# A change to a kernel

A Trainium2 kernel in raw Bass. Each change is traced through the code before it is run; then its result is given, and at the end why.

## The inputs

From the reference program:

~~~python
kernel_name = 'mk_seq_preln_d1_jaxref_r4_61c83c'
_drawn_inputs = setup_inputs
def setup_inputs(seed: int=0):
    np.random.seed(seed)
    _w = jnp.asarray
    def _L0_attn_setup():
        import jax, jax.numpy as jnp
        import numpy as np
        D_MODEL = 256
        N_HEADS = 16
        D_HEAD = D_MODEL // N_HEADS
        B, T = (2, 512)
        EPS = 1e-05
        key = jax.random.key(seed)
        ks = jax.random.split(key, 5)
        s = 1.0 / np.sqrt(D_MODEL)
        return {'x': jax.random.normal(ks[0], (B, T, D_MODEL), dtype=jnp.float32), 'W_q': jax.random.normal(ks[1], (D_MODEL, D_MODEL), dtype=jnp.float32) * s, 'W_k': jax.random.normal(ks[2], (D_MODEL, D_MODEL), dtype=jnp.float32) * s, 'W_v': jax.random.normal(ks[3], (D_MODEL, D_MODEL), dtype=jnp.float32) * s, 'W_o': jax.random.normal(ks[4], (D_MODEL, D_MODEL), dtype=jnp.float32) * s, 'gn_weight': jnp.ones((D_MODEL,), dtype=jnp.float32), 'gn_bias': jnp.zeros((D_MODEL,), dtype=jnp.float32)}
    _L0_attn_in = _L0_attn_setup()
    def _L0_ffn_setup():
        import jax, jax.numpy as jnp
        import numpy as np
        E = 8
        TOPK = 2
        PRIME = 11
        HASH_OFF = 7919
        N_SHARED = 1
        key = jax.random.key(seed)
        ks = jax.random.split(key, 8)
        B, T, C, Hs, Hr = (4, 2048, 256, 512, 256)
        sc = lambda k, shape, fan: jax.random.normal(k, shape, jnp.float32) * fan ** (-0.5)
        return {'x': jax.random.normal(ks[0], (B, T, C), jnp.float32), 't_emb': jax.random.normal(ks[1], (B, C), jnp.float32), 'sw1': sc(ks[2], (C, Hs), C), 'sb1': jnp.zeros((Hs,), jnp.float32), 'sw3': sc(ks[3], (C, Hs), C), 'sb3': jnp.zeros((Hs,), jnp.float32), 'sw2': sc(ks[4], (Hs, C), Hs), 'sb2': jnp.zeros((C,), jnp.float32), 'w1': sc(ks[5], (E, C, Hr), C), 'b1': jnp.zeros((E, Hr), jnp.float32), 'w2': sc(ks[6], (E, Hr, C), Hr), 'b2': jnp.zeros((E, C), jnp.float32)}
    _L0_ffn_in = _L0_ffn_setup()
    _d = {'L0_attn_x': _L0_attn_in['x'], 'L0_attn_W_q': _L0_attn_in['W_q'], 'L0_attn_W_k': _L0_attn_in['W_k'], 'L0_attn_W_v': _L0_attn_in['W_v'], 'L0_attn_W_o': _L0_attn_in['W_o'], 'L0_attn_gn_weight': _L0_attn_in['gn_weight'], 'L0_attn_gn_bias': _L0_attn_in['gn_bias'], 'L0_ffn_t_emb': _L0_ffn_in['t_emb'], 'L0_ffn_sw1': _L0_ffn_in['sw1'], 'L0_ffn_sb1': _L0_ffn_in['sb1'], 'L0_ffn_sw3': _L0_ffn_in['sw3'], 'L0_ffn_sb3': _L0_ffn_in['sb3'], 'L0_ffn_sw2': _L0_ffn_in['sw2'], 'L0_ffn_sb2': _L0_ffn_in['sb2'], 'L0_ffn_w1': _L0_ffn_in['w1'], 'L0_ffn_b1': _L0_ffn_in['b1'], 'L0_ffn_w2': _L0_ffn_in['w2'], 'L0_ffn_b2': _L0_ffn_in['b2']}
    _x0 = _d['L0_attn_x']
    _d['L0_attn_x'] = jax.random.normal(jax.random.fold_in(jax.random.key(seed), 1), (4, 1024, 256), dtype=_x0.dtype)
    del _x0
    return _d
def setup_inputs(seed=0):
    import zlib
    import numpy as np
    out = dict(_drawn_inputs(seed))
    spreads = {'L0_attn_gn_weight': (1.0, 0.2),
     'L0_attn_gn_bias': (0.0, 0.1),
     'L0_ffn_sb1': (0.0, 0.375),
     'L0_ffn_sb3': (0.0, 0.393),
     'L0_ffn_sb2': (0.0, 0.1),
     'L0_ffn_b1': (0.0, 0.503),
     'L0_ffn_b2': (0.0, 0.341)}
    factors = {}
    for name, (base, spread) in spreads.items():
        noise = np.random.default_rng([zlib.crc32(name.encode()), seed]).standard_normal(out[name].shape)
        drawn = base * np.exp(spread * noise) if base else spread * noise
        out[name] = jnp.asarray(drawn.astype(out[name].dtype))
    for name, factor in factors.items():
        out[name] = (out[name] * factor).astype(out[name].dtype)
    return out
~~~

## The kernel

This version passes the check below. Parts that the changes do not touch are left out, as marked.

~~~python
from contextlib import ExitStack
import concourse.bass as bass
from concourse import mybir
F32 = mybir.dt.float32
F32R = mybir.dt.float32r
ALU = mybir.AluOpType
ACT = mybir.ActivationFunctionType
P = 128
NBATCH, T, D = 4, 1024, 256
CB = D // P
NH, DH = 16, 16
EPS = 1e-5
SUPER = 256
NSUP = T // SUPER
PARTS = NBATCH * NSUP
TILES = SUPER // P
CH = 64
CPS = SUPER // CH
CPB = T // CH
GROUPS = NH * DH // P
PAIRS = 4
NE = 8
HS, HR = 512, 256
MS, MR = HS // P, HR // P
HALF = T // 2
WARM_UP = (5, 2)
ORDER = [NE - 1] + list(range(NE - 1))
MASK_COLS = dict(ident=(0, P), blockmask=(P, 2 * P), headmean=(2 * P, 3 * P), causal=(3 * P, 3 * P + CH),
                  parity=(3 * P + CH, 3 * P + CH + 2), fade=(3 * P + CH + 2, 3 * P + CH + 4))
MASK_W = 3 * P + CH + 4
class SplitWeight:
    def __init__(self, nc, ctx, name, shape, lo_first=False):
        if not lo_first:
            self.hi = ctx.enter_context(nc.sbuf_tensor(name + "_hi", shape, F32R))
        with nc.sbuf_tensor(name + "_raw", shape, F32) as self.raw:
            pass
        self.lo = ctx.enter_context(nc.sbuf_tensor(name + "_lo", shape, F32R))
        if lo_first:
            self.hi = ctx.enter_context(nc.sbuf_tensor(name + "_hi", shape, F32R))
    def flat(self, part, first=0, end=None):
        a = part[:, first:end]
        return a.rearrange("p a b -> p (a b)") if len(a.shape) == 3 else a.rearrange("p a b c -> p (a b c)")
def moe_retention(nc, xa, xs, wattn, gnw, gnb, sw1, sw3, sw2, w1, w2, sb1, sb3, b1, sb2, b2, decay, masks, out):
    x1_dram = nc.dram_tensor("x1_scratch", [NBATCH, P, NE * D], F32).ap()
    last = NBATCH - 1
    with ExitStack() as ctx:
        def sem(name):
            return ctx.enter_context(nc.semaphore(name))
        banks = [ctx.enter_context(nc.psum_tensor(f"bank{i}", [P, 512], F32)) for i in range(8)]
        p_bank, y_bank = banks[0:4], banks[4]
        a_bank, b_bank, c_bank = banks[5:8]
# ... lines 52 to 55 left out
        def sb(name, shape, dt=F32, stack=ctx):
            return stack.enter_context(nc.sbuf_tensor(name, shape, dt))
# ... lines 58 to 84 left out
        with ExitStack() as phase1:
            def sb_1(name, shape, dt=F32):
                return sb(name, shape, dt, phase1)
# ... lines 88 to 98 left out
            pm = [sb_1(f"pm{p}", [P, CPS * GROUPS, CH]) for p in range(PAIRS)]
            yhi, ylo = [None] * 2, [None] * 2
            for i in range(2):
                yhi[i] = sb_1(f"yhi{i}", [P, GROUPS, T], F32R)
                if i:
                    with nc.sbuf_tensor("slot_scratch", [P, 2, D], F32) as slot_scratch:
                        pass
                ylo[i] = sb_1(f"ylo{i}", [P, GROUPS, T], F32R)
            wo_raw = sb_1("wo_raw", [P, CB, D])
            wo_hi = sb_1("wo_hi", [P, CB, D], F32R)
            wo_lo = sb_1("wo_lo", [P, CB, D], F32R)
# ... lines 110 to 123 left out
        elo = [sb(f"elo{i}", [P, MR, 2 * P], F32R) for i in range(4)]
        def const(name):
            return msk[:, slice(*MASK_COLS[name])]
        def expert_buffer(e):
            return 3 if e == NE - 1 else e % 3
        ident, headmean, causal, parity, fade = (const(n) for n in ("ident", "headmean", "causal", "parity", "fade"))
        x_landed = [sem(f"x_landed{i}") for i in range(NSUP)]
# ... lines 131 to 133 left out
        whi_ready, wlo_ready, v_cleared, kexp_cleared, half_set = (
            sem(n) for n in ("whi_ready", "wlo_ready", "v_cleared", "kexp_cleared", "half_set"))
        dve_passed, pool_passed = sem("dve_passed"), sem("pool_passed")
        ln_stats, ln_aggr, ln_var, ln_rstd, xn_ready = (sem(n) for n in ("ln_stats", "ln_aggr", "ln_var", "ln_rstd", "xn_ready"))
        t_done, xhi_ready, xlo_ready = sem("t_done"), sem("xhi_ready"), sem("xlo_ready")
        q_done, k_done, v_done, kt_done = (sem(n) for n in ("q_done", "k_done", "v_done", "kt_done"))
        qT_ready, kT_ready, keo_ready, v_copied, kexp_copied = (
            sem(n) for n in ("qT_ready", "kT_ready", "keo_ready", "v_copied", "kexp_copied"))
        sc_done, pm_ready, y_done, yhi_ready, ylo_ready, y_stats = (
            sem(n) for n in ("sc_done", "pm_ready", "y_done", "yhi_ready", "ylo_ready", "y_stats"))
        s_done, s_first, s_ready, s_carried = (sem(n) for n in ("s_done", "s_first", "s_ready", "s_carried"))
# ... lines 145 to 170 left out
            def load_x(h):
                if h >= NSUP:
                    sp.wait_ge(t_done, h - NSUP + 1)
                sp.dma_start(xin[h % NSUP][:], xa[h]).then_inc(x_landed[h % NSUP], 16)
            def load_ffn(i):
                w, at = ffn_piece(i)
                src = (sw1, sw3, w1, w1, w1, w1, sw2, w2, w2, w2, w2)[i]
                sp.dma_start(w.raw[:, at], src[:, at]).then_inc(ffn_landed[i], 16)
            def store_x1(b):
                sp.wait_ge(x1_ready, (b + 1) * 4)
                sp.dma_start(x1_dram[b], xres[:]).then_inc(x1_stored, 16)
            def next_xres(b):
                if b:
                    sp.wait_ge(x1_stored, b * 16)
                sp.dma_start(xres[:], xs[b]).then_inc(xres_landed, 16)
# ... lines 186 to 242 left out
        def _(pe):
            def split_product(o, w, x, first=True, last=True):
                n = len(w)
                for c in range(n):
                    for j, (l, r) in enumerate(((0, 0), (1, 0), (0, 1))):
                        mm = nc.tensor.matmul(o, w[c][l], x[c][r], start=first and c == 0 and j == 0,
                                              stop=last and c == n - 1 and j == 2)
                return mm
            def transpose_x(h):
                pe.wait_ge(xn_ready, h + 1)
                if h:
                    pe.wait_ge(v_copied, h)
                for c in range(CB):
                    for t in range(TILES):
                        mm = nc.tensor.transpose(a_bank[:, c * SUPER + t * P:c * SUPER + (t + 1) * P],
                                                 xin[h % NSUP][:, t, c * P:(c + 1) * P], ident)
                mm.then_inc(t_done, 1)
            def project_v(h):
                pe.wait_ge(xlo_ready, h + 1)
                if h == 0:
                    pe.wait_ge(wlo_ready, 1)
                for t in range(TILES):
                    w = [(xhi[:, c, t * P:(t + 1) * P], xlo[:, c, t * P:(t + 1) * P]) for c in range(CB)]
                    mm = split_product(a_bank[:, t * D:(t + 1) * D], w, [(wqkv_split.hi[:, 2, c, :], wqkv_split.lo[:, 2, c, :]) for c in range(CB)])
                mm.then_inc(v_done, 1)
            def project_channels(bank, i, done):
                x = [(xhi[:, c, :], xlo[:, c, :]) for c in range(CB)]
                for g in range(GROUPS):
                    w = [(wqkv_split.hi[:, i, c, g * P:(g + 1) * P], wqkv_split.lo[:, i, c, g * P:(g + 1) * P]) for c in range(CB)]
                    mm = split_product(bank[:, g * SUPER:(g + 1) * SUPER], w, x)
                mm.then_inc(done, 1)
            def project_k(h):
                if h == 0:
                    pe.wait_ge(wlo_ready, 2)
                else:
                    pe.wait_ge(kexp_copied, h)
                project_channels(c_bank, 1, k_done)
            def project_q(h):
                if h == 0:
                    pe.wait_ge(wlo_ready, 3)
                else:
                    pe.wait_ge(s_ready, h)
                project_channels(b_bank, 0, q_done)
            def k_by_tokens(h):
                pe.wait_ge(kT_ready, h + 1)
                for t in range(TILES):
                    for g in range(GROUPS):
                        o = (t * GROUPS + g) * P
                        mm = nc.tensor.transpose(c_bank[:, o:o + P], kT[:, g, t * P:(t + 1) * P], ident)
                mm.then_inc(kt_done, 1)
            def scores(h):
                pe.wait_ge(keo_ready, h + 1)
                pe.wait_ge(qT_ready, h + 1)
                b, s = h // NSUP, h % NSUP
                if b and s == 1:
                    pe.wait_ge(gn_ve, b)
                elif b and s == 2:
                    pe.wait_ge(ob_copied, b)
                elif b and s == 3:
                    pe.wait_ge(x1_ready, (b - 1) * 4 + 2)
                elif b > 1:
                    pe.wait_ge(x1_ready, (b - 1) * 4)
                for c in range(CPS):
                    for g in range(GROUPS):
                        o = (c * GROUPS + g) * CH
                        for p in range(PAIRS):
                            at = slice(32 * p, 32 * p + 32)
                            mm = nc.tensor.matmul(p_bank[p][:, o:o + CH], keo[at, c, g, :, :],
                                                  qT[h % 2][at, g, c * CH:(c + 1) * CH], start=True, stop=True)
                mm.then_inc(sc_done, 1)
            def state_sums(h):
                pe.wait_ge(kexp_copied, h + 1)
                pe.wait_ge(v_copied, h + 1)
                pe.wait_ge(qT_ready, h + 1)
                for c in range(CPS):
                    n = 2 - c % 2
                    for g in range(GROUPS):
                        o = (g * CPS + c) * 32
                        for p in range(PAIRS):
                            r = g * PAIRS + p
                            mm = nc.tensor.matmul(b_bank[32 * p:32 * p + 32, o:o + n * 32].rearrange("p (n e) -> p n e", n=n),
                                                  kexp[:, c, r, :], vexp[h % 2][:, c, r, :].unsqueeze(1).broadcast_to([P, n, 32]),
                                                  start=(c == 0 and g == 0), stop=True, skip_group_check=True)
                mm.then_inc(s_done, 1)
            def from_state(h):
                pe.wait_ge(s_ready, h + 1)
                if h:
                    pe.wait_ge(y_stats, h)
                first = 0 if h % NSUP else 1
                for c in range(first, CPS):
                    for g in range(GROUPS):
                        o = g * SUPER + c * CH
                        for p in range(PAIRS):
                            at = slice(32 * p, 32 * p + 32)
                            nc.tensor.matmul(y_bank[at, o:o + CH], state[h % 2][at, g, c, :], qT[h % 2][at, g, c * CH:(c + 1) * CH],
                                             start=(c == first and g == 0), stop=False, skip_group_check=True)
            def from_scores(h):
                pe.wait_ge(pm_ready, (h + 1) * PAIRS)
                for c in range(CPS):
                    for g in range(GROUPS):
                        o = g * SUPER + c * CH
                        for p in range(PAIRS):
                            mm = nc.tensor.matmul(y_bank[32 * p:32 * p + 32, o:o + CH], vexp[h % 2][:, c, g * PAIRS + p, :],
                                                  pm[p][:, c * GROUPS + g, :], start=False, stop=True, skip_group_check=True)
                mm.then_inc(y_done, 1)
            def head_means(b, bank):
                pe.wait_ge(gn_aggr, b + 1)
                nc.tensor.matmul(bank[:, 0:GROUPS], headmean, y_mv[:, :, 0], start=True, stop=True).then_inc(gn_mean, 1)
            def head_vars(b, bank):
                pe.wait_ge(gn_e, b + 1)
                nc.tensor.matmul(bank[:, 8:8 + GROUPS], headmean, y_e[:], start=True, stop=True).then_inc(gn_var, 1)
            def output_bias(b, bank):
                pe.wait_ge(bb_ready, b + 1)
                for c in range(CB):
                    mm = nc.tensor.matmul(bank[:, 0:D], y_bb[:, c, :], wo_raw[:, c, :], start=(c == 0), stop=(c == CB - 1))
                mm.then_inc(ob_done, 1)
            def output(b, j, bank):
                if j == 0:
                    pe.wait_ge(ylo_ready, (b + 1) * NSUP)
                    pe.wait_ge(wolo_ready, b + 1)
                for i in range(2):
                    hi, lo = (y[b % 2][:].rearrange("p g (n s) -> p g s n", s=NE) for y in (yhi, ylo))
                    w = [(hi[:, c, 2 * j + i], lo[:, c, 2 * j + i]) for c in range(CB)]
                    mm = split_product(bank[:, i * D:(i + 1) * D], w, [(wo_hi[:, c, :], wo_lo[:, c, :]) for c in range(CB)])
                mm.then_inc(o_done, 1)
            def step(h):
                b, s = h // NSUP, h % NSUP
                if h + 1 < PARTS:
                    project_v(h + 1)
                    if b and s == 0:
                        pe.wait_ge(pm_ready, h * PAIRS + 1)
                        head_means(b - 1, p_bank[0])
                    project_k(h + 1)
                    project_q(h + 1)
                    k_by_tokens(h + 1)
                    if b and s == 0:
                        head_vars(b - 1, p_bank[0])
                    if h + 2 < PARTS:
                        transpose_x(h + 2)
                else:
                    transpose_x2(0, 0)
                    pe.wait_ge(s_ready, PARTS)
                    transpose_x2(0, 1)
                if b and s == 1:
                    pe.wait_ge(pm_ready, h * PAIRS + 2)
                    output_bias(b - 1, p_bank[1])
                if b and s >= 2:
                    for j in range(2 * (s - 2), 2 * (s - 2) + 2):
                        pe.wait_ge(pm_ready, h * PAIRS + (j + 1))
                        output(b - 1, j, p_bank[j])
                if h + 1 == PARTS:
                    transpose_x2(0, 2)
                    transpose_x2(0, 3)
                from_state(h)
                from_scores(h)
                if h + 1 < PARTS:
                    scores(h + 1)
                    state_sums(h + 1)
            def transpose_x2(b, j):
                half, c = j // CB, j % CB
                if j == 0 and not (isinstance(b, int) and b == 0):
                    pe.wait_ge(gelu_ready, b * NE)
                if c == 0:
                    pe.wait_ge(xn2_ready, b * 2 + (half + 1))
                for t in range(4):
                    mm = nc.tensor.transpose(t2_bank[j][:, t * P:(t + 1) * P],
                                             xl[:, 4 * half + t, c * P:(c + 1) * P], ident)
                mm.then_inc(t2_done, 1)
            def shared(b, i, between=None):
                half, m = i // MS, i % MS
# ... lines 413 to 453 left out
            def experts(b, more):
# ... lines 455 to 464 left out
                slot(b, NE - 1)
            pe.wait_ge(v_cleared, 1)
            zeros = vexp[0][:].rearrange("p c h e -> p (c h e)")
            def warm_up(n):
                for _ in range(n):
                    nc.tensor.matmul(c_bank[:, 0:2 * P], zeros[:, 0:P], zeros[:, 0:2 * P], start=True, stop=True)
            warm_up(WARM_UP[0])
            pe.wait_ge(msk_landed, 16)
            transpose_x(0)
            warm_up(WARM_UP[1])
            project_v(0)
            project_k(0)
            project_q(0)
            k_by_tokens(0)
            transpose_x(1)
            scores(0)
            state_sums(0)
            for h in range(PARTS):
                step(h)
            pe.wait_ge(c2_landed, 48)
# ... lines 485 to 505 left out
        def _(act):
            def high_x(h):
                act.wait_ge(t_done, h + 1)
                nc.scalar.activation(xhi[:].rearrange("p c t -> p (c t)"), a_bank[:], ACT.Copy).then_inc(xhi_ready, 1)
            def by_heads(dst, bank):
                src = bank[:].rearrange("p (t r h e) -> p t r h e", t=TILES, h=2, e=DH)
                dst = dst[:].rearrange("p (t f) r (h e) -> p t f r h e", f=2, h=2)
                for f in range(2):
                    for h2 in range(2):
                        cp = nc.scalar.activation(dst[64 * h2:64 * h2 + 64, :, f, :, h2, :],
                                                  src[64 * f:64 * f + 64, :, :, h2, :], ACT.Copy)
                return cp
            def copy_v(h):
                act.wait_ge(v_done, h + 1)
                by_heads(vexp[h % 2], a_bank).then_inc(v_copied, 1)
            def copy_k(h):
                act.wait_ge(kt_done, h + 1)
                by_heads(kexp, c_bank).then_inc(kexp_copied, 1)
            def spread_k(h):
                act.wait_ge(kT_ready, h + 1)
                for odd in range(2):
                    cp = nc.scalar.activation(keo[:, :, :, odd, :], kT[:].rearrange("p g (c j) -> p c g j", c=CPS), ACT.Copy,
                                              scale=parity[:, odd:odd + 1])
                cp.then_inc(keo_ready, 1)
            def high_y(h):
                b, s = h // NSUP, h % NSUP
                act.wait_ge(y_done, h + 1)
                if b > 1:
                    act.wait_ge(o_done, (b - 1) * 4)
                nc.scalar.activation(yhi[b % 2][:, :, s * SUPER:(s + 1) * SUPER], y_bank[:].rearrange("p (g i) -> p g i", g=GROUPS),
                                     ACT.Copy).then_inc(yhi_ready, 1)
            def high_wo(b):
                act.wait_ge(gn_a, b + 1)
                if b == 0:
                    act.wait_ge(w_landed[3], 16)
                if b:
                    act.wait_ge(o_done, b * 4)
                for c in range(CB):
                    hi = nc.scalar.activation(wo_hi[:, c, :], wo_raw[:, c, :], ACT.Copy, scale=y_a[:, c:c + 1])
                hi.then_inc(wohi_ready, 1)
            def copy_bias(b, bank):
                act.wait_ge(ob_done, b + 1)
                nc.scalar.activation(o_bias[:], bank[:, 0:D], ACT.Copy).then_inc(ob_copied, 1)
            def high_ffn(i):
                w, at = ffn_piece(i)
                act.wait_ge(ffn_landed[i], 16)
                if i >= 6:
                    nc.scalar.activation(w.raw[:, at], w.raw[:, at], ACT.Copy, scale=0.5 if i == 6 else 0.25).then_inc(ffn_scaled, 1)
                    act.wait_ge(ffn_scaled, i - 5)
                nc.scalar.activation(w.hi[:, at], w.raw[:, at], ACT.Copy).then_inc(ffn_hi, 1)
            def step(h):
                b, s = h // NSUP, h % NSUP
                if b and s == 1:
                    high_wo(b - 1)
                if h + 1 < PARTS:
                    copy_v(h + 1)
                    spread_k(h + 1)
                    copy_k(h + 1)
                    if h + 2 < PARTS:
                        high_x(h + 2)
                else:
                    for j in range(4):
                        high_x2(0, j)
                if b and s == 1:
                    copy_bias(b - 1, p_bank[1])
                high_y(h)
                if h < 11:
                    high_ffn(h)
            def high_x2(b, j):
                half, c = j // CB, j % CB
                act.wait_ge(t2_done, b * 4 + (j + 1))
                cp = nc.scalar.activation(x2hi[:, c, half * HALF:(half + 1) * HALF], t2_bank[j][:], ACT.Copy)
                if half == 0:
                    cp = nc.scalar.activation(x2hi[:, c, T:T + P], t2_bank[j][:, 0:P], ACT.Copy)
                cp.then_inc(x2hi_ready, 1)
# ... lines 581 to 586 left out
            def high_gate(b, i):
                act.wait_ge(gf_ready, b * 8 + (i + 1))
                nc.scalar.activation(ghi[i // MS][:, i % MS, :], gf[i % 3][:], ACT.Copy).then_inc(ghi_ready, 1)
            def experts(b, more):
                for q in range(NE):
# ... lines 592 to 600 left out
                    ge.then_inc(gelu_ready, 1)
                    act.wait_ge(gelu_ready, b * NE + (q + 1))
                    nc.scalar.activation(ehi[expert_buffer(e)][:], hf[q % 2][:], ACT.Copy).then_inc(ehi_ready, 1)
                    if q == 1:
                        high_gate(b, 2 * MS - 1)
                if more:
                    for j in range(4):
                        high_x2(b + 1, j)
            for i in (2, 1, 0):
                act.dma_start(wqkv_split.raw[:, i], wattn[:, i]).then_inc(w_landed[i], 16)
            for i in (2, 1, 0):
                act.wait_ge(w_landed[i], 16)
                nc.scalar.activation(wqkv_split.hi[:, i], wqkv_split.raw[:, i], ACT.Copy).then_inc(whi_ready, 1)
                if i == 1:
                    high_x(0)
            act.wait_ge(v_cleared, 2)
            act.wait_ge(kexp_cleared, 1)
            copy_v(0)
            act.wait_ge(msk_landed, 16)
            spread_k(0)
            copy_k(0)
            high_x(1)
            for h in range(PARTS):
                step(h)
# ... lines 625 to 645 left out
        def _(dve):
            def passed(s, value):
                dve.wait_ge(s, value)
                dve.sem_inc(dve_passed, 1)
            def ln_sums(h):
                x = xin[h % NSUP]
                dve.wait_ge(x_landed[h % NSUP], (h // NSUP + 1) * 16)
                for t in range(TILES):
                    st = nc.vector.bn_stats(ln_st[:, t, :], x[:, t, :])
                st.then_inc(ln_stats, 1)
                passed(ln_stats, h + 1)
                for t in range(TILES):
                    ag = nc.vector.bn_aggr(ln_mv[:, t, :], ln_st[:, t, :])
                ag.then_inc(ln_aggr, 1)
                dve.wait_ge(ln_aggr, h + 1)
                nc.vector.tensor_scalar(ln_ve[:], ln_mv[:, :, 1], EPS, None, ALU.add).then_inc(ln_var, 1)
            def ln_apply(h):
                x = xin[h % NSUP]
                dve.wait_ge(ln_rstd, h + 1)
                for t in range(TILES):
                    ts = nc.vector.tensor_scalar(x[:, t, :], x[:, t, :], ln_mv[:, t, 0:1], ln_r[:, t:t + 1], ALU.subtract, ALU.mult)
                ts.then_inc(xn_ready, 1)
            def low_x(h):
                dve.wait_ge(xhi_ready, h + 1)
                nc.vector.tensor_tensor(xlo[:].rearrange("p c t -> p (c t)"), a_bank[:],
                                        xhi[:].rearrange("p c t -> p (c t)").bitcast(F32), ALU.subtract).then_inc(xlo_ready, 1)
            def decay_k(h):
                dve.wait_ge(k_done, h + 1)
                nc.vector.tensor_tensor(kT[:], c_bank[:].rearrange("p (g t) -> p g t", g=GROUPS), dec[:, 1],
                                        ALU.mult).then_inc(kT_ready, 1)
            def decay_q(h):
                dve.wait_ge(q_done, h + 1)
                nc.vector.tensor_tensor(qT[h % 2][:], b_bank[:].rearrange("p (g t) -> p g t", g=GROUPS), dec[:, 0],
                                        ALU.mult).then_inc(qT_ready, 1)
            def mask_scores(h):
                dve.wait_ge(sc_done, h + 1)
                for p in range(PAIRS):
                    nc.vector.tensor_tensor(pm[p][:], p_bank[p][:].rearrange("p (a i) -> p a i", i=CH),
                                            causal.unsqueeze(1).broadcast_to([P, CPS * GROUPS, CH]), ALU.mult).then_inc(pm_ready, 1)
            def add_state(h):
                b, s = h // NSUP, h % NSUP
                now, then = state[h % 2], state[(h + 1) % 2]
                dve.wait_ge(s_done, h + 1)
                sums = b_bank[:, 0:GROUPS * CPS * 32].rearrange("p (g c e) -> p g c e", g=GROUPS, c=CPS)
                if s == 0:
                    nc.vector.tensor_copy(now[:, :, 1:3, :], sums[:, :, 0:2, :]).then_inc(s_first, 1)
                else:
                    dve.wait_ge(s_carried, b * (NSUP - 1) + s)
                    nc.vector.tensor_tensor(now[:, :, 1:3, :], sums[:, :, 0:2, :],
                                            now[:, :, 0, :].unsqueeze(2).broadcast_to([P, GROUPS, 2, 32]), ALU.add).then_inc(s_first, 1)
                dve.wait_ge(s_first, h + 1)
                nc.vector.tensor_tensor(now[:, :, 3:5, :], sums[:, :, 2:4, :],
                                        now[:, :, 2, :].unsqueeze(2).broadcast_to([P, GROUPS, 2, 32]), ALU.add).then_inc(s_ready, 1)
                if s < NSUP - 1:
                    dve.wait_ge(s_ready, h + 1)
                    for g in range(GROUPS):
                        ts = nc.vector.tensor_scalar(then[:, g, 0, :], now[:, g, CPS, :], fade[:, g:g + 1], None, ALU.mult)
                    ts.then_inc(s_carried, 1)
            def low_y(h):
                b, s = h // NSUP, h % NSUP
                at = slice(s * SUPER, (s + 1) * SUPER)
                if h == NSUP:
                    dve.wait_ge(bias_ready, 2)
                dve.wait_ge(yhi_ready, h + 1)
                nc.vector.tensor_tensor(ylo[b % 2][:, :, at], y_bank[:].rearrange("p (g i) -> p g i", g=GROUPS),
                                        yhi[b % 2][:, :, at].bitcast(F32), ALU.subtract).then_inc(ylo_ready, 1)
            def y_sums(h):
                for g in range(GROUPS):
                    st = nc.vector.bn_stats(y_st[:, g, h % NSUP, :], y_bank[:, g * SUPER:(g + 1) * SUPER])
                st.then_inc(y_stats, 1)
            def gn_channels(b):
                passed(y_stats, (b + 1) * NSUP)
                for g in range(GROUPS):
                    ag = nc.vector.bn_aggr(y_mv[:, g, :], y_st[:, g, :, :].rearrange("p s k -> p (s k)"))
                ag.then_inc(gn_aggr, 1)
            def gn_spread(b, bank):
                dve.wait_ge(gn_mean, b + 1)
                nc.vector.tensor_copy(y_mh[:], bank[:, 0:GROUPS])
                nc.vector.tensor_tensor(y_d[:], bank[:, 0:GROUPS], y_mv[:, :, 0], ALU.subtract).then_inc(gn_dev, 1)
                dve.wait_ge(gn_dev, b + 1)
                nc.vector.tensor_tensor(y_dd[:], y_d[:], y_d[:], ALU.mult).then_inc(gn_sq, 1)
                dve.wait_ge(gn_sq, b + 1)
                nc.vector.tensor_tensor(y_e[:], y_dd[:], y_mv[:, :, 1], ALU.add).then_inc(gn_e, 1)
            def gn_eps(b, bank):
                dve.wait_ge(gn_var, b + 1)
                nc.vector.tensor_scalar(y_ve[:], bank[:, 8:8 + GROUPS], EPS, None, ALU.add).then_inc(gn_ve, 1)
            def gn_affine(b):
                dve.wait_ge(gn_rstd, b + 1)
                nc.vector.tensor_tensor(y_a[:], y_r[:], gn_w[:], ALU.mult).then_inc(gn_a, 1)
                dve.wait_ge(gn_a, b + 1)
                nc.vector.tensor_tensor(y_ma[:], y_mh[:], y_a[:], ALU.mult).then_inc(gn_ma, 1)
                dve.wait_ge(gn_ma, b + 1)
                nc.vector.tensor_tensor(y_b[:], gn_b[:], y_ma[:], ALU.subtract).then_inc(gn_ready, 1)
            def low_wo(b):
                dve.wait_ge(wohi_ready, b + 1)
                if b:
                    dve.wait_ge(o_done, b * 4)
                for c in range(CB):
                    lo = nc.vector.scalar_tensor_tensor(wo_lo[:, c, :], wo_raw[:, c, :], y_a[:, c:c + 1], wo_hi[:, c, :].bitcast(F32),
                                                        ALU.mult, ALU.subtract)
                lo.then_inc(wolo_ready, 1)
            def residual(b, j, bank):
                dve.wait_ge(xres_biased, b * 4 + (j + 1))
                dve.wait_ge(o_done, b * 4 + (j + 1))
                part = xres[:, 2 * j:2 * j + 2, :].rearrange("p s d -> p (s d)")
                nc.vector.tensor_tensor(part, bank[:], part, ALU.add).then_inc(x1_ready, 1)
            def slot_bias_means(half):
                at = slice(4 * half, 4 * half + 4)
                if half == 0:
                    dve.wait_ge(bias_part, NE + 1)
                nc.vector.scalar_tensor_tensor(slot_bias[:, at, :], slot_bias[:, at, :], 0.25, sbias.unsqueeze(1).broadcast_to([P, 4, D]),
                                               ALU.mult, ALU.add).then_inc(bias_ready, 1)
            def step(h):
                b, s = h // NSUP, h % NSUP
                mask_scores(h)
                add_state(h)
                if h + 1 < PARTS:
                    decay_k(h + 1)
                    if b and s == 0:
                        gn_spread(b - 1, p_bank[0])
                    if h + 2 < PARTS:
                        ln_apply(h + 2)
                    else:
                        ln2_sums(0, 0)
                    decay_q(h + 1)
                    if b and s == 0:
                        gn_eps(b - 1, p_bank[0])
                else:
                    ln2_apply(0, 1)
                    low_x2(0, 0)
                    low_x2(0, 1)
                if h + 3 < PARTS:
                    ln_sums(h + 3)
                if h + 2 < PARTS:
                    low_x(h + 2)
                elif h + 2 == PARTS:
                    ln2_apply(0, 0)
                    ln2_sums(0, 1)
                if b and s == 0:
                    gn_affine(b - 1)
                if b and s == 1:
                    low_wo(b - 1)
                if b and s >= 2:
                    for j in range(2 * (s - 2), 2 * (s - 2) + 2):
                        residual(b - 1, j, p_bank[j])
                if h + 1 == PARTS:
                    low_x2(0, 2)
                    low_x2(0, 3)
                low_y(h)
                y_sums(h)
                if s == NSUP - 1:
                    gn_channels(b)
                if h in (2, 3):
                    slot_bias_means(h - 2)
            def ln2_sums(b, half):
                if half == 0:
                    dve.wait_ge(xl_landed, (b + 1) * 16)
                for t in range(4):
                    bs = nc.vector.bn_stats(ln2_st[:, t, :], xl[:, 4 * half + t, :])
                bs.then_inc(ln2_stats, 1)
                passed(ln2_stats, b * 2 + (half + 1))
                for t in range(4):
                    ag = nc.vector.bn_aggr(ln2_mv[:, t, :], ln2_st[:, t, :])
                ag.then_inc(ln2_aggr, 1)
                dve.wait_ge(ln2_aggr, b * 2 + (half + 1))
                nc.vector.tensor_scalar(ln2_ve[:], ln2_mv[:, :, 1], EPS, None, ALU.add).then_inc(ln2_var, 1)
            def ln2_apply(b, half):
                dve.wait_ge(ln2_rstd, b * 2 + (half + 1))
                for t in range(4):
                    ts = nc.vector.tensor_scalar(xl[:, 4 * half + t, :], xl[:, 4 * half + t, :], ln2_mv[:, t, 0:1], ln2_r[:, t:t + 1],
                                                 ALU.subtract, ALU.mult)
                ts.then_inc(xn2_ready, 1)
            def low_x2(b, j):
                half, c = j // CB, j % CB
                dve.wait_ge(x2hi_ready, b * 4 + (j + 1))
                at = slice(half * HALF, (half + 1) * HALF)
                tt = nc.vector.tensor_tensor(x2lo[:, c, at], t2_bank[j][:], x2hi[:, c, at].bitcast(F32), ALU.subtract)
                if half == 0:
                    tt = nc.vector.tensor_tensor(x2lo[:, c, T:T + P], t2_bank[j][:, 0:P], x2hi[:, c, T:T + P].bitcast(F32),
                                                 ALU.subtract)
                tt.then_inc(x2lo_ready, 1)
# ... lines 827 to 839 left out
            def low_expert(b, q):
                k = expert_buffer(ORDER[q])
                dve.wait_ge(ehi_ready, b * NE + (q + 1))
                nc.vector.tensor_tensor(elo[k][:], hf[q % 2][:], ehi[k][:].bitcast(F32), ALU.subtract).then_inc(elo_ready, 1)
# ... lines 844 to 864 left out
            for i in range(2):
                nc.vector.memset(vexp[i][:], 0.0).then_inc(v_cleared, 1)
            ln_sums(0)
            ln_apply(0)
            ln_sums(1)
            def low_w(i):
                lo, raw, hi = (w[:, 2 - i] for w in (wqkv_split.lo, wqkv_split.raw, wqkv_split.hi))
                dve.wait_ge(whi_ready, i + 1)
                nc.vector.tensor_tensor(lo, raw, hi.bitcast(F32), ALU.subtract).then_inc(wlo_ready, 1)
            low_w(0)
            low_w(1)
# ... lines 876 to 881 left out
            decay_q(0)
            ln_sums(2)
            low_x(1)
            dve.wait_ge(gn_landed, 32)
            for h in range(PARTS):
                step(h)
            gn_spread(last, c_bank)
# ... lines 889 to 912 left out
            def passed(s, value):
                pool.wait_ge(s, value)
                pool.sem_inc(pool_passed, 1)
            def ln_power(h):
                pool.wait_ge(ln_var, h + 1)
                nc.gpsimd.tensor_tensor(ln_r[:], ln_ve[:], minus_half[:, 0:TILES], ALU.pow).then_inc(ln_rstd, 1)
            def gn_power(b):
                pool.wait_ge(gn_ve, b + 1)
                nc.gpsimd.tensor_tensor(y_r[:], y_ve[:], minus_half[:, 0:GROUPS], ALU.pow).then_inc(gn_rstd, 1)
# ... lines 922 to 936 left out
            def step(h):
                b, s = h // NSUP, h % NSUP
                if b and s == 0:
                    gn_power(b - 1)
                if b and s == 1:
                    spread_bias(b - 1)
                if h + 3 < PARTS:
                    ln_power(h + 3)
                if h == 1:
                    slot_bias_sums()
                if h + 2 == PARTS:
                    ln2_power(0, 0)
                    ln2_power(0, 1)
                if b and s == 1:
                    bias_xres(b - 1)
                if h < 11:
                    low_ffn(h)
            def ln2_power(b, half):
                pool.wait_ge(ln2_var, b * 2 + (half + 1))
                nc.gpsimd.tensor_tensor(ln2_r[:], ln2_ve[:], minus_half[:], ALU.pow).then_inc(ln2_rstd, 1)
# ... lines 957 to 984 left out
def constants():
# ... lines 986 to 997 left out
    masks[:, slice(*MASK_COLS["causal"])] = np.tile(time[None, :] >= time[:, None], (2, 1))
# ... lines 999 to 1001 left out
def kernel(**inputs):
# ... lines 1003 to 1007 left out
    def by_partition(w):
        return w.reshape(-1, P, w.shape[-1]).transpose(1, 0, 2)
# ... lines 1010 to 1033 left out
    args = {k: nc.dram_tensor(k, v.shape, mybir.dt.from_np(v.dtype), kind="ExternalInput").ap() for k, v in arrays.items()}
    out = nc.dram_tensor("out", [NBATCH, P, NE * D], F32, kind="ExternalOutput").ap()
# ... lines 1036 to 1040 left out
~~~

## The check

Each version is built for the chip and then run in the instruction-level simulator with its race detector on. The run must end, and the outputs must be finite and agree with the reference within bounds. A version can fail by a data race, a semaphore race, a deadlock, NaN or inf, wrong values, a read of memory that it has not written, or a refusal by the build. The simulator fills memory that was never written with NaN and refuses most reads of bytes that still belong to an earlier tile.

## Change 1, to the kernel above

~~~diff
--- before.py
+++ after.py
@@ -99,11 +99,11 @@
             pm = [sb_1(f"pm{p}", [P, CPS * GROUPS, CH]) for p in range(PAIRS)]
             yhi, ylo = [None] * 2, [None] * 2
             for i in range(2):
-                yhi[i] = sb_1(f"yhi{i}", [P, GROUPS, T], F32R)
+                yhi[i] = sb_1(f"yhi{i}", [P, GROUPS, NE, P], F32R)
                 if i:
                     with nc.sbuf_tensor("slot_scratch", [P, 2, D], F32) as slot_scratch:
                         pass
-                ylo[i] = sb_1(f"ylo{i}", [P, GROUPS, T], F32R)
+                ylo[i] = sb_1(f"ylo{i}", [P, GROUPS, NE, P], F32R)
             wo_raw = sb_1("wo_raw", [P, CB, D])
             wo_hi = sb_1("wo_hi", [P, CB, D], F32R)
             wo_lo = sb_1("wo_lo", [P, CB, D], F32R)
@@ -124,6 +124,8 @@
         elo = [sb(f"elo{i}", [P, MR, 2 * P], F32R) for i in range(4)]
         def const(name):
             return msk[:, slice(*MASK_COLS[name])]
+        def slots_of_y():
+            return y_bank[:].rearrange("p (g n s) -> p g s n", g=GROUPS, s=NE)
         def expert_buffer(e):
             return 3 if e == NE - 1 else e % 3
         ident, headmean, causal, parity, fade = (const(n) for n in ("ident", "headmean", "causal", "parity", "fade"))
@@ -251,16 +253,17 @@
             def transpose_x(h):
                 pe.wait_ge(xn_ready, h + 1)
                 if h:
-                    pe.wait_ge(v_copied, h)
+                    pe.wait_ge(qT_ready, h)
                 for c in range(CB):
                     for t in range(TILES):
-                        mm = nc.tensor.transpose(a_bank[:, c * SUPER + t * P:c * SUPER + (t + 1) * P],
+                        mm = nc.tensor.transpose(b_bank[:, c * SUPER + t * P:c * SUPER + (t + 1) * P],
                                                  xin[h % NSUP][:, t, c * P:(c + 1) * P], ident)
                 mm.then_inc(t_done, 1)
             def project_v(h):
-                pe.wait_ge(xlo_ready, h + 1)
                 if h == 0:
-                    pe.wait_ge(wlo_ready, 1)
+                    pe.wait_ge(wlo_ready, 3)
+                else:
+                    pe.wait_ge(s_ready, h)
                 for t in range(TILES):
                     w = [(xhi[:, c, t * P:(t + 1) * P], xlo[:, c, t * P:(t + 1) * P]) for c in range(CB)]
                     mm = split_product(a_bank[:, t * D:(t + 1) * D], w, [(wqkv_split.hi[:, 2, c, :], wqkv_split.lo[:, 2, c, :]) for c in range(CB)])
@@ -272,16 +275,15 @@
                     mm = split_product(bank[:, g * SUPER:(g + 1) * SUPER], w, x)
                 mm.then_inc(done, 1)
             def project_k(h):
+                pe.wait_ge(xlo_ready, h + 1)
                 if h == 0:
-                    pe.wait_ge(wlo_ready, 2)
+                    pe.wait_ge(wlo_ready, 1)
                 else:
                     pe.wait_ge(kexp_copied, h)
                 project_channels(c_bank, 1, k_done)
             def project_q(h):
                 if h == 0:
-                    pe.wait_ge(wlo_ready, 3)
-                else:
-                    pe.wait_ge(s_ready, h)
+                    pe.wait_ge(wlo_ready, 2)
                 project_channels(b_bank, 0, q_done)
             def k_by_tokens(h):
                 pe.wait_ge(kT_ready, h + 1)
@@ -313,14 +315,13 @@
             def state_sums(h):
                 pe.wait_ge(kexp_copied, h + 1)
                 pe.wait_ge(v_copied, h + 1)
-                pe.wait_ge(qT_ready, h + 1)
                 for c in range(CPS):
                     n = 2 - c % 2
                     for g in range(GROUPS):
                         o = (g * CPS + c) * 32
                         for p in range(PAIRS):
                             r = g * PAIRS + p
-                            mm = nc.tensor.matmul(b_bank[32 * p:32 * p + 32, o:o + n * 32].rearrange("p (n e) -> p n e", n=n),
+                            mm = nc.tensor.matmul(a_bank[32 * p:32 * p + 32, o:o + n * 32].rearrange("p (n e) -> p n e", n=n),
                                                   kexp[:, c, r, :], vexp[h % 2][:, c, r, :].unsqueeze(1).broadcast_to([P, n, 32]),
                                                   start=(c == 0 and g == 0), stop=True, skip_group_check=True)
                 mm.then_inc(s_done, 1)
@@ -361,28 +362,27 @@
                     pe.wait_ge(ylo_ready, (b + 1) * NSUP)
                     pe.wait_ge(wolo_ready, b + 1)
                 for i in range(2):
-                    hi, lo = (y[b % 2][:].rearrange("p g (n s) -> p g s n", s=NE) for y in (yhi, ylo))
-                    w = [(hi[:, c, 2 * j + i], lo[:, c, 2 * j + i]) for c in range(CB)]
+                    w = [(yhi[b % 2][:, c, 2 * j + i, :], ylo[b % 2][:, c, 2 * j + i, :]) for c in range(CB)]
                     mm = split_product(bank[:, i * D:(i + 1) * D], w, [(wo_hi[:, c, :], wo_lo[:, c, :]) for c in range(CB)])
                 mm.then_inc(o_done, 1)
             def step(h):
                 b, s = h // NSUP, h % NSUP
                 if h + 1 < PARTS:
-                    project_v(h + 1)
-                    if b and s == 0:
-                        pe.wait_ge(pm_ready, h * PAIRS + 1)
-                        head_means(b - 1, p_bank[0])
                     project_k(h + 1)
+                state_sums(h)
+                if b and s == 0:
+                    pe.wait_ge(pm_ready, h * PAIRS + 1)
+                    head_means(b - 1, p_bank[0])
+                if h + 1 < PARTS:
                     project_q(h + 1)
+                from_state(h)
+                if h + 1 < PARTS:
                     k_by_tokens(h + 1)
-                    if b and s == 0:
-                        head_vars(b - 1, p_bank[0])
-                    if h + 2 < PARTS:
-                        transpose_x(h + 2)
                 else:
                     transpose_x2(0, 0)
-                    pe.wait_ge(s_ready, PARTS)
                     transpose_x2(0, 1)
+                if b and s == 0:
+                    head_vars(b - 1, p_bank[0])
                 if b and s == 1:
                     pe.wait_ge(pm_ready, h * PAIRS + 2)
                     output_bias(b - 1, p_bank[1])
@@ -393,11 +393,12 @@
                 if h + 1 == PARTS:
                     transpose_x2(0, 2)
                     transpose_x2(0, 3)
-                from_state(h)
                 from_scores(h)
                 if h + 1 < PARTS:
+                    project_v(h + 1)
+                    if h + 2 < PARTS:
+                        transpose_x(h + 2)
                     scores(h + 1)
-                    state_sums(h + 1)
             def transpose_x2(b, j):
                 half, c = j // CB, j % CB
                 if j == 0 and not (isinstance(b, int) and b == 0):
@@ -472,13 +473,12 @@
             pe.wait_ge(msk_landed, 16)
             transpose_x(0)
             warm_up(WARM_UP[1])
-            project_v(0)
             project_k(0)
             project_q(0)
+            project_v(0)
             k_by_tokens(0)
             transpose_x(1)
             scores(0)
-            state_sums(0)
             for h in range(PARTS):
                 step(h)
             pe.wait_ge(c2_landed, 48)
@@ -506,7 +506,7 @@
         def _(act):
             def high_x(h):
                 act.wait_ge(t_done, h + 1)
-                nc.scalar.activation(xhi[:].rearrange("p c t -> p (c t)"), a_bank[:], ACT.Copy).then_inc(xhi_ready, 1)
+                nc.scalar.activation(xhi[:].rearrange("p c t -> p (c t)"), b_bank[:], ACT.Copy).then_inc(xhi_ready, 1)
             def by_heads(dst, bank):
                 src = bank[:].rearrange("p (t r h e) -> p t r h e", t=TILES, h=2, e=DH)
                 dst = dst[:].rearrange("p (t f) r (h e) -> p t f r h e", f=2, h=2)
@@ -532,8 +532,8 @@
                 act.wait_ge(y_done, h + 1)
                 if b > 1:
                     act.wait_ge(o_done, (b - 1) * 4)
-                nc.scalar.activation(yhi[b % 2][:, :, s * SUPER:(s + 1) * SUPER], y_bank[:].rearrange("p (g i) -> p g i", g=GROUPS),
-                                     ACT.Copy).then_inc(yhi_ready, 1)
+                n = SUPER // NE
+                nc.scalar.activation(yhi[b % 2][:, :, :, s * n:(s + 1) * n], slots_of_y(), ACT.Copy).then_inc(yhi_ready, 1)
             def high_wo(b):
                 act.wait_ge(gn_a, b + 1)
                 if b == 0:
@@ -558,17 +558,18 @@
                 if b and s == 1:
                     high_wo(b - 1)
                 if h + 1 < PARTS:
-                    copy_v(h + 1)
                     spread_k(h + 1)
                     copy_k(h + 1)
-                    if h + 2 < PARTS:
-                        high_x(h + 2)
                 else:
                     for j in range(4):
                         high_x2(0, j)
                 if b and s == 1:
                     copy_bias(b - 1, p_bank[1])
                 high_y(h)
+                if h + 2 < PARTS:
+                    high_x(h + 2)
+                if h + 1 < PARTS:
+                    copy_v(h + 1)
                 if h < 11:
                     high_ffn(h)
             def high_x2(b, j):
@@ -606,18 +607,18 @@
                 if more:
                     for j in range(4):
                         high_x2(b + 1, j)
-            for i in (2, 1, 0):
+            for i in (1, 0, 2):
                 act.dma_start(wqkv_split.raw[:, i], wattn[:, i]).then_inc(w_landed[i], 16)
-            for i in (2, 1, 0):
+            for i in (1, 0, 2):
                 act.wait_ge(w_landed[i], 16)
                 nc.scalar.activation(wqkv_split.hi[:, i], wqkv_split.raw[:, i], ACT.Copy).then_inc(whi_ready, 1)
-                if i == 1:
+                if i == 0:
                     high_x(0)
-            act.wait_ge(v_cleared, 2)
-            act.wait_ge(kexp_cleared, 1)
-            copy_v(0)
             act.wait_ge(msk_landed, 16)
             spread_k(0)
+            act.wait_ge(v_cleared, 2)
+            copy_v(0)
+            act.wait_ge(kexp_cleared, 1)
             copy_k(0)
             high_x(1)
             for h in range(PARTS):
@@ -667,7 +668,7 @@
                 ts.then_inc(xn_ready, 1)
             def low_x(h):
                 dve.wait_ge(xhi_ready, h + 1)
-                nc.vector.tensor_tensor(xlo[:].rearrange("p c t -> p (c t)"), a_bank[:],
+                nc.vector.tensor_tensor(xlo[:].rearrange("p c t -> p (c t)"), b_bank[:],
                                         xhi[:].rearrange("p c t -> p (c t)").bitcast(F32), ALU.subtract).then_inc(xlo_ready, 1)
             def decay_k(h):
                 dve.wait_ge(k_done, h + 1)
@@ -686,7 +687,7 @@
                 b, s = h // NSUP, h % NSUP
                 now, then = state[h % 2], state[(h + 1) % 2]
                 dve.wait_ge(s_done, h + 1)
-                sums = b_bank[:, 0:GROUPS * CPS * 32].rearrange("p (g c e) -> p g c e", g=GROUPS, c=CPS)
+                sums = a_bank[:, 0:GROUPS * CPS * 32].rearrange("p (g c e) -> p g c e", g=GROUPS, c=CPS)
                 if s == 0:
                     nc.vector.tensor_copy(now[:, :, 1:3, :], sums[:, :, 0:2, :]).then_inc(s_first, 1)
                 else:
@@ -703,12 +704,12 @@
                     ts.then_inc(s_carried, 1)
             def low_y(h):
                 b, s = h // NSUP, h % NSUP
-                at = slice(s * SUPER, (s + 1) * SUPER)
+                at = slice(s * (SUPER // NE), (s + 1) * (SUPER // NE))
                 if h == NSUP:
                     dve.wait_ge(bias_ready, 2)
                 dve.wait_ge(yhi_ready, h + 1)
-                nc.vector.tensor_tensor(ylo[b % 2][:, :, at], y_bank[:].rearrange("p (g i) -> p g i", g=GROUPS),
-                                        yhi[b % 2][:, :, at].bitcast(F32), ALU.subtract).then_inc(ylo_ready, 1)
+                nc.vector.tensor_tensor(ylo[b % 2][:, :, :, at], slots_of_y(), yhi[b % 2][:, :, :, at].bitcast(F32),
+                                        ALU.subtract).then_inc(ylo_ready, 1)
             def y_sums(h):
                 for g in range(GROUPS):
                     st = nc.vector.bn_stats(y_st[:, g, h % NSUP, :], y_bank[:, g * SUPER:(g + 1) * SUPER])
@@ -761,30 +762,24 @@
                 add_state(h)
                 if h + 1 < PARTS:
                     decay_k(h + 1)
-                    if b and s == 0:
-                        gn_spread(b - 1, p_bank[0])
-                    if h + 2 < PARTS:
-                        ln_apply(h + 2)
-                    else:
-                        ln2_sums(0, 0)
                     decay_q(h + 1)
-                    if b and s == 0:
-                        gn_eps(b - 1, p_bank[0])
                 else:
                     ln2_apply(0, 1)
                     low_x2(0, 0)
                     low_x2(0, 1)
+                if b and s == 0:
+                    gn_spread(b - 1, p_bank[0])
                 if h + 3 < PARTS:
                     ln_sums(h + 3)
-                if h + 2 < PARTS:
-                    low_x(h + 2)
+                elif h + 2 == PARTS:
+                    ln2_sums(0, 0)
+                if b and s == 0:
+                    gn_eps(b - 1, p_bank[0])
+                if h + 3 < PARTS:
+                    ln_apply(h + 3)
                 elif h + 2 == PARTS:
                     ln2_apply(0, 0)
                     ln2_sums(0, 1)
-                if b and s == 0:
-                    gn_affine(b - 1)
-                if b and s == 1:
-                    low_wo(b - 1)
                 if b and s >= 2:
                     for j in range(2 * (s - 2), 2 * (s - 2) + 2):
                         residual(b - 1, j, p_bank[j])
@@ -793,8 +788,14 @@
                     low_x2(0, 3)
                 low_y(h)
                 y_sums(h)
+                if h + 2 < PARTS:
+                    low_x(h + 2)
                 if s == NSUP - 1:
                     gn_channels(b)
+                if b and s == 0:
+                    gn_affine(b - 1)
+                if b and s == 1:
+                    low_wo(b - 1)
                 if h in (2, 3):
                     slot_bias_means(h - 2)
             def ln2_sums(b, half):
@@ -868,7 +869,7 @@
             ln_apply(0)
             ln_sums(1)
             def low_w(i):
-                lo, raw, hi = (w[:, 2 - i] for w in (wqkv_split.lo, wqkv_split.raw, wqkv_split.hi))
+                lo, raw, hi = (w[:, (1, 0, 2)[i]] for w in (wqkv_split.lo, wqkv_split.raw, wqkv_split.hi))
                 dve.wait_ge(whi_ready, i + 1)
                 nc.vector.tensor_tensor(lo, raw, hi.bitcast(F32), ALU.subtract).then_inc(wlo_ready, 1)
             low_w(0)
@@ -882,6 +883,7 @@
             decay_q(0)
             ln_sums(2)
             low_x(1)
+            ln_apply(2)
             dve.wait_ge(gn_landed, 32)
             for h in range(PARTS):
                 step(h)
~~~

### Trace

1. Hunks, in order.
- `yhi`/`ylo` become `[P, GROUPS, NE, P]`.
- `slots_of_y()` is a new view of `y_bank`.
- `transpose_x` moves from `a_bank` to `b_bank`, and waits `qT_ready` instead of `v_copied`.
- `project_v` waits `wlo_ready` 3 or `s_ready`. `project_k` takes the `xlo_ready` wait. `project_q` loses its `s_ready` wait.
- `state_sums` goes to `a_bank` without the `qT_ready` wait.
- `output` indexes slots directly. The PE `step` and prologue are reordered.
- ACT: `high_x` reads `b_bank`, `high_y` writes by slot, and step, weight order and prologue are reordered.
- DVE: `low_x`, `add_state` and `low_y` change bank or view. `step` is reordered, `low_w` uses `(1, 0, 2)[i]`, and `ln_apply(2)` joins the prologue.

2. Slot layout. Size per partition: 2·8·128·4 = 8192 bytes, as 2·1024·4 before, so the `slot_scratch` overlap with `ylo[1]` keeps its bytes. The view `"p (g n s) -> p g s n"` with g=2, s=8 gives n=32, shape [128,2,8,32]. Token n·8+slot of part s lands at `[g, slot, s*32+n]`. The old read used `"p g (n s) -> p g s n"` with 128 values of n, and 32·s+n is that same n. For s=3 the columns are 96:128, the last ones. `output` reads `[:, c, 2*j+i, :]`, slots 0 to 7 for j 0 to 3. Values match.

3. Are these operands legal? Three free dims over one partition dim, PSUM plus SBUF on VectorE. `add_state` already has a `tensor_tensor` with dims (g, 2, 32) and a stride-zero input, which does not collapse. Only one input is PSUM, and the outputs lie in SBUF. Legal.

4. `b_bank` life, h=0: `transpose_x(0)`, then ACT `high_x(0)` after `t_done` 1, then DVE `low_x(0)` after `xhi_ready` 1. `project_k(0)` waits `xlo_ready` 1, and `project_q(0)` follows it on PE, so the bank is free for q. `decay_q(0)` reads, and `transpose_x(1)` waits `qT_ready` 1. Middle, step 6: `project_k(7)` waits `xlo_ready` 8, q(7) overwrites, and `transpose_x(8)` waits `qT_ready` 8, which is `decay_q(7)`. Last: `transpose_x(15)` is in step 13 with `qT_ready` 15. Each reader is closed before each writer.

5. `a_bank` life: `project_v(h)`, then ACT `copy_v(h)`, then `state_sums(h)` after `v_copied` h+1, then `add_state(h)` after `s_done` h+1. `project_v(h+1)` waits `s_ready` h+1. That increment sits on the second sum, and the DVE waits `s_first` before it, so both reads of the bank are over. No pair of engines shares the bank.

6. Did the removed `qT_ready` wait in `state_sums` guard more than `b_bank`? `from_state(h)` reads `qT[h % 2]`, and `scores(h)`, earlier on PE, waited `qT_ready` h+1. The Trainium skill on TensorE states that matmuls start and end in program order, which the next step also uses.

7. Overwrites of single and paired buffers.
- `xhi`/`xlo`: `high_x(h+2)` waits `t_done` h+3, and `transpose_x(h+2)` follows k, q and v of h+1 on PE.
- `kexp`: `copy_k(h+1)` waits `kt_done` h+2, and `k_by_tokens(h+1)` comes after `state_sums(h)` in the same step.
- `kT`: `decay_k(h+1)` follows `project_k(h+1)`, which waits `kexp_copied` h+1; ACT does `spread_k(h)` before `copy_k(h)`.
- `keo`: `spread_k(h+1)` depends on `project_k(h+1)`, after `scores(h)`.
- `vexp`: `copy_v(h+1)` follows `project_v(h+1)`, after `from_scores(h-1)`.
- `state`: `add_state(h)` needs `state_sums(h)`, issued after `from_state(h-1)`; this covers slot 0 of the other copy as well.
- `qT`: `decay_q(h+1)` follows `project_q(h+1)`, after `from_state(h-1)`.
All are ordered.

8. `y_bank`: `from_state(h)` waits `y_stats` h, the last reader of the previous part. Between it and `from_scores` PE writes c, p or t2 banks. The t2 assignment is left out; the old code issued `transpose_x2` then `from_state` with no wait on the copies, so a passing t2 set cannot hold `y_bank`. The start clear covers the bank's four quadrants, so later `start=False` chunks overwrite where no bit is set.

9. Could the engines wait in a circle? Step 0:
- PE `project_k(1)` needs `xlo_ready` 2 (prologue `low_x(1)`) and `kexp_copied` 1.
- `state_sums(0)` needs `v_copied` 1.
- q(1) follows; `from_state(0)` needs `s_ready` 1.
- `k_by_tokens(1)` needs `decay_k(1)`.
- `from_scores(0)` and v(1) follow.
- `transpose_x(2)` needs `xn_ready` 3, from the added prologue `ln_apply(2)`, and `qT_ready` 2.
- ACT runs spread, `copy_k`, `high_y(0)`, `high_x(2)`, `copy_v(1)`, the order in which PE produces them.
- DVE ends with `low_y`, `y_sums`, `low_x(2)`.
No backward edge.

10. Step 4 adds the norm. PE: `head_means` needs `pm_ready` 17, then q(5), and `head_vars` needs `gn_e` 1. DVE reaches `gn_spread` after `decay_q(5)`, whose q precedes `head_vars`. Pool runs `gn_power(0)` before `ln_power(7)`; DVE does `ln_sums(7)`, `gn_eps`, then `ln_apply(7)`, so `gn_ve` comes before the wait for `ln_rstd` 8. `gn_affine` moves to the end of the step. `high_wo(0)` opens ACT step 5 and `low_wo(0)` closes DVE step 5, before `output` in step 6. `scores(5)` waits `gn_ve` 1, so `p_bank[0]` is read out. `spread_bias` and `bias_xres` are partly unseen, but their printed positions are unchanged.

11. Layer norm scratch. `ln_apply(h+3)` now follows `ln_sums(h+3)` in one step, so `ln_mv` and `ln_r` are consumed before `ln_sums(h+4)`. `ln_power(h+4)` waits `ln_var`, incremented after that apply on the DVE's FIFO queue. At h=13 neither branch runs. At h=14 `ln2_sums(0,0)`, `ln2_apply(0,0)` and `ln2_sums(0,1)` run in the old relative order, so the `passed` count order stays.

12. Weights. ACT increments `whi_ready` for k, q, v; `low_w` takes indices 1, 0, 2; the PE waits are 1, 2, 3 in that order. `raw` and `lo` overlap slice for slice, and each slice's `hi` is made before its `lo`. `low_w(2)` is in left-out lines, yet the old `project_q(0)` needed `wlo_ready` 3 before `decay_q(0)`, so it comes early enough.

13. Last step, h=15. The removed explicit `s_ready` PARTS wait is replaced by `from_state(15)`, which waits `s_ready` 16 before `transpose_x2(0, 0)`. By then v, k and q of 15 were copied: `state_sums(15)` waited `v_copied` 16 and `kexp_copied` 16, and `scores(15)` waited `qT_ready` 16. ACT `high_x2` before `high_y(15)` matches the transposes before `from_scores(15)`.

14. Weighing: no fault was met. The riskiest new access is `state_sums` and `project_v` sharing `a_bank`; `pe.wait_ge(s_ready, h)` in `project_v` closes it, with `v_copied` on the other side. Left-out SP and tail lines leave a small residue. The forecast is a pass.

Verdict before the run: it passes the check (chance of passing: 88 in 100).

### Result

The version passed the check. It also gave the right result on a Trainium2 chip.

## Why change 1 passed

A near version failed with a data race:

~~~text
RaceCondition: Single-core race (core 0)
READ(xhi) without proper synchronization with prior op WRITE(xhi) which is Activation instruction #25, but this READ is only synchronized with Activation instructions through #18.
Prior Instruction I-4334 : ACT Activation wait:S[t_done]>=3 out=[dt.float32r@xhi_set:[[512, 128], [1, 512]]] in=[dt.float32@bank6_set:[[512, 128], [1, 512]], 0, 1, 0] func=ActivationFunctionType.Copy  update:S[xhi_ready]++1
[cut]
~~~

From that version to this one:

~~~diff
--- before.py
+++ after.py
@@ -379,6 +379,4 @@
                 if h + 1 < PARTS:
                     k_by_tokens(h + 1)
-                    if h + 2 < PARTS:
-                        transpose_x(h + 2)
                 else:
                     transpose_x2(0, 0)
@@ -399,4 +397,6 @@
                 if h + 1 < PARTS:
                     project_v(h + 1)
+                    if h + 2 < PARTS:
+                        transpose_x(h + 2)
                     scores(h + 1)
             def transpose_x2(b, j):
@@ -561,6 +561,4 @@
                     spread_k(h + 1)
                     copy_k(h + 1)
-                    if h + 2 < PARTS:
-                        high_x(h + 2)
                 else:
                     for j in range(4):
@@ -569,4 +567,6 @@
                     copy_bias(b - 1, p_bank[1])
                 high_y(h)
+                if h + 2 < PARTS:
+                    high_x(h + 2)
                 if h + 1 < PARTS:
                     copy_v(h + 1)
@@ -776,6 +776,4 @@
                 if b and s == 0:
                     gn_eps(b - 1, p_bank[0])
-                if h + 2 < PARTS:
-                    low_x(h + 2)
                 if h + 3 < PARTS:
                     ln_apply(h + 3)
@@ -791,4 +789,6 @@
                 low_y(h)
                 y_sums(h)
+                if h + 2 < PARTS:
+                    low_x(h + 2)
                 if s == NSUP - 1:
                     gn_channels(b)
~~~

The fragile place is the single pair `xhi`/`xlo`. Part h+1 is now read by k, then q, then much later by v, while `high_x(h+2)` and then `low_x(h+2)` refill the pair. `high_x` waits only `act.wait_ge(t_done, h + 1)`, so the safety must come from where `transpose_x` stands on the TensorE queue. In this version `project_v(h + 1)` is issued before `transpose_x(h + 2)`. The Trainium skill's TensorE page says matmuls start and complete in program order, so `t_done` h+3 implies that v of h+1 has finished reading.

The near version had `transpose_x(h + 2)` right after `k_by_tokens(h + 1)`, ahead of `project_v(h + 1)`. Its message names the write: ACT Copy into `xhi` with `wait:S[t_done]>=3`, which is `high_x(2)`. The message as printed does not name the reader; likely it is `project_v(1)`, which no longer sits before that increment. Nothing then orders `project_v(1)` against the refill, and it could take part 2's values for part 1.

The first two hunks restore the order on TensorE. The ACT and DVE moves follow it; whether the TensorE move alone would pass was not run. The deciding rule is in the code, plus the in-order completion from the skill page.

The trace in hindsight. The forecast was right. Step 7 decided it: "`transpose_x(h+2)` follows k, q and v of h+1 on PE" is exactly what the near version lacked.

Step 9 is false where it says that ACT's list is "the order in which PE produces them". TensorE issues `project_v(1)` before `transpose_x(2)`, whereas ACT runs `high_x(2)` before `copy_v(1)`. No cycle follows, because `transpose_x(2)` waits `xn_ready` 3 and `qT_ready` 2, not `v_copied`.

Step 14 ranked `a_bank` riskiest; the recorded failure concerned `xhi`, which step 7 had closed.

Step 8 inferred the unseen t2 banks from the old order, and steps 10 and 12 rested partly on left-out lines. The pass settles those doubts for the simulator, and the correct chip result agrees.

To carry over. When a kernel's matmuls are reordered around a single-buffered operand, find the increment that permits its refill and check that every TensorE reader of the old contents, the latest moved one included, is issued before that increment on the in-order TensorE queue.
